# A change to a kernel

A Trainium2 kernel in raw Bass. Each change is traced through the code before it is run; then its result is given, and at the end why.

## The inputs

From the reference program:

~~~python
kernel_name = 'mk_flamingo_gated_d1_seqx_r8_b203c1'
~~~

The reference program's inputs, by name, type and shape:

~~~text
x: float32 [8, 128, 256]
ctx_2048: float32 [8, 128, 256]
g_xattn: float32 [1]
g_ffn: float32 [1]
L0_ffn_w1: float32 [1024, 256]
L0_ffn_b1: float32 [1024]
L0_ffn_w2: float32 [256, 1024]
L0_ffn_b2: float32 [256]
~~~

## The kernel

This version passes the check below.

~~~python
from contextlib import ExitStack
import concourse.bass as bass
from concourse import mybir
F32 = mybir.dt.float32
F32R = mybir.dt.float32r
BF16 = mybir.dt.bfloat16
ALU = mybir.AluOpType
ACT = mybir.ActivationFunctionType
P = 128
def flamingo_gated_block(
    nc: bass.Bass,
    x: bass.AP,
    ctx_kv: bass.AP,
    g_xattn: bass.AP,
    g_ffn: bass.AP,
    w1: bass.AP,
    b1: bass.AP,
    w2: bass.AP,
    b2: bass.AP,
    out: bass.AP,
):
    B, D, N = x.shape
    F = w1.shape[0]
    NC = N // P
    FC = F // P
    TOKENS = B * D
    PAIRS = B // 2
    HALF_W = FC // 2
    UNIT = 512
    GROUPS = [(0, 2), (2, 4), (4, 8)]
    units = []
    first_unit = []
    for a, b in GROUPS:
        first_unit.append(len(units))
        slots = UNIT // ((b - a) * D)
        units += [(a, b, range(j, j + slots)) for j in range(0, FC, slots)]
    NU = len(units)
    SM_SCALE = float(D) ** -0.5
    LN_EPS = 1e-5
    QUANT_EPS = 1e-8
    HALF_MEAN = 0.5 / (F * N)
    assert D == P and N == 2 * P and F % (2 * P) == 0 and all((b - a) * D <= UNIT for a, b in GROUPS)
    with ExitStack() as stack:
        def sb(name, shape, dt=F32):
            return stack.enter_context(nc.sbuf_tensor(name, shape, dt))
        def sem(name):
            return stack.enter_context(nc.semaphore(name))
        x_sb = sb("x_sb", [P, B, N])
        c_sb = sb("c_sb", [P, B, N])
        w1_sb = sb("w1_sb", [P, FC, N])
        w2_sb = sb("w2_sb", [P, NC, F])
        b1_sb = sb("b1_sb", [P, FC])
        b2_sb = sb("b2_sb", [P, N])
        gates = sb("gates", [P, 2])
        ident = sb("ident", [P, P])
        ident16 = sb("ident16", [P, P], BF16)
        ones = sb("ones", [P, P])
        neg_half = sb("neg_half", [P, B])
        stats1 = sb("stats1", [P, B, 6])
        mv1 = sb("mv1", [P, B, 2])
        var1 = sb("var1", [P, B])
        rstd1 = sb("rstd1", [P, B])
        q_sb = sb("q_sb", [P, B, N])
        ctxT = sb("ctxT", [P, B, NC, P])
        PR = 3
        probs = sb("probs", [P, PR, NC, N])
        tg = sb("tg", [P, 2])
        x1 = sb("x1", [P, B, N])
        stats2 = sb("stats2", [P, B, 6])
        mv2 = sb("mv2", [P, B, 2])
        var2 = sb("var2", [P, B])
        rstd2 = sb("rstd2", [P, B])
        z_sb = sb("z_sb", [P, B, N])
        zT_hi = sb("zT_hi", [P, NC, TOKENS], F32R)
        zT_lo = sb("zT_lo", [P, NC, TOKENS], F32R)
        w1_abs = sb("w1_abs", [P, F * N // P])
        row_abs = sb("row_abs", [P, 2, 2])
        thr = sb("thr", [P, 2])
        large = sb("large", [P, F * N // P], BF16)
        t1 = sb("t1", [P, FC, N], BF16)
        t2 = sb("t2", [P, NC, F], BF16)
        w_sign = sb("w_sign", [P, 2, F * N // P], BF16)
        w1T = sb("w1T", [P, FC, NC, P], F32R)
        w2T = sb("w2T", [P, FC, N], F32R)
        GR = 3
        act = sb("act", [P, GR, UNIT])
        act_hi = sb("act_hi", [P, NU, UNIT], F32R)
        act_lo = sb("act_lo", [P, NU, UNIT], F32R)
        b2g = sb("b2g", [P, N])
        x1b = x_sb
        out_sb = q_sb
        banks = [stack.enter_context(nc.psum_tensor(f"bank{i}", [P, 512], F32)) for i in range(8)]
        score_ps = [banks[0], banks[1]]
        pv_ps = [banks[2], banks[3]]
        tr_ps = [banks[4], banks[5]]
        z_ps = [banks[6], banks[7], banks[6], banks[4]]
        mean_ps = [banks[7], banks[6]]
        wt_ps = [banks[4], banks[5], banks[5], banks[4]]
        h_ps = [banks[0], banks[1], banks[2], banks[3]]
        NH = len(h_ps)
        o_ps = [banks[6], banks[7]]
        x_loads = [(0, 1), (1, 2), (2, 4), (4, 8)]
        load_of = [next(i for i, (a, b) in enumerate(x_loads) if a <= n < b) for n in range(B)]
        x_in = [sem(f"x_in{i}") for i in range(len(x_loads))]
        c_in = [sem(f"c_in{i}") for i in range(len(x_loads))]
        w1_in, w2_in = sem("w1_in"), sem("w2_in")
        g1_in, g2_in, b1_in, b2_in = sem("g1_in"), sem("g2_in"), sem("b1_in"), sem("b2_in")
        ident_zero, ident_one, ident_ready, const_ready = (
            sem("ident_zero"), sem("ident_one"), sem("ident_ready"), sem("const_ready"))
        stats1_done, mv1_done, var1_done, rstd1_done, q_done = (
            sem("stats1_done"), sem("mv1_done"), sem("var1_done"), sem("rstd1_done"), sem("q_done"))
        ctx_tr, ctxT_done = sem("ctx_tr"), sem("ctxT_done")
        scores_done, probs_done, pv_done = sem("scores_done"), sem("probs_done"), sem("pv_done")
        tg_done, x1_done = sem("tg_done"), sem("x1_done")
        stats2_done, mv2_done, var2_done, rstd2_done, z_done = (
            sem("stats2_done"), sem("mv2_done"), sem("var2_done"), sem("rstd2_done"), sem("z_done"))
        z_tr, zhi_done, zlo_done = sem("z_tr"), sem("zhi_done"), sem("zlo_done")
        abs_done, mean_done, thr_done = sem("abs_done"), sem("mean_done"), sem("thr_done")
        sign_done, large_done, tern_done = sem("sign_done"), sem("large_done"), sem("tern_done")
        tern2_done = sem("tern2_done")
        hi2_done = sem("hi2_done")
        w_tr, wT_done = sem("w_tr"), sem("wT_done")
        h_done, act_done, hi_done, lo_done = sem("h_done"), sem("act_done"), sem("hi_done"), sem("lo_done")
        b2g_done, x1b_done, o_done, out_done, stored = (
            sem("b2g_done"), sem("x1b_done"), sem("o_done"), sem("out_done"), sem("stored"))
        x_dram = x.rearrange("b d n -> d b n")
        c_dram = ctx_kv.rearrange("b d n -> d b n")
        out_dram = out.rearrange("b d n -> d b n")
        w1_dram = w1.rearrange("(p j) n -> p j n", j=FC)
        b1_dram = b1.rearrange("(p j) -> p j", j=FC)
        w2_dram = w2.rearrange("(c p) f -> p c f", p=P)
        WCOLS = F * N // P
        w1_flat = w1_sb[:, :, :].rearrange("p j n -> p (j n)")
        w2_flat = w2_sb[:, :, :].rearrange("p c f -> p (c f)")
        t1_flat = t1[:, :, :].rearrange("p j n -> p (j n)")
        t2_flat = t2[:, :, :].rearrange("p c f -> p (c f)")
        HI_ON_VECTOR = [u for u in range(NU) if len(units[u][2]) > 1]
        hi_count = [sum(v not in HI_ON_VECTOR for v in range(u + 1)) for u in range(NU)]
        w_flat = [w1_flat, w2_flat]
        abs_flat = [w1_abs[:, :], w1_flat]
        block = stack.enter_context(nc.Block())
        @block.sync
        def _(sp):
            def load_batches(i):
                a, b = x_loads[i]
                sp.dma_start(x_sb[:, a:b, :], x_dram[:, a:b, :]).then_inc(x_in[i], 16)
                sp.dma_start(c_sb[:, a:b, :], c_dram[:, a:b, :]).then_inc(c_in[i], 16)
            load_batches(0)
            load_batches(1)
            load_batches(2)
            load_batches(3)
            sp.dma_start(w1_sb[:, :, :], w1_dram).then_inc(w1_in, 16)
            sp.dma_start(w2_sb[:, :, :], w2_dram).then_inc(w2_in, 16)
            sp.dma_start(b1_sb[:, :], b1_dram).then_inc(b1_in, 16)
            sp.dma_start(b2_sb[:, :], b2.partition_broadcast(P)).then_inc(b2_in, 16)
            for b in range(B):
                sp.wait_ge(out_done, b + 1)
                sp.dma_start(out_dram[:, b, :], out_sb[:, b, :]).then_inc(stored, 16)
            sp.wait_ge(stored, 16 * B)
        @block.gpsimd
        def _(pool):
            nc.gpsimd.memset(ident[:, :], 0.0).then_inc(ident_zero, 1)
            nc.gpsimd.memset(neg_half[:, :], -0.5).then_inc(const_ready, 1)
            pool.wait_ge(ident_zero, 1)
            nc.gpsimd.affine_select(out=ident[:, :], in_=ident[:, :], compare_op=ALU.not_equal, fill=1.0,
                                    base=0, pattern=[[-1, P]], channel_multiplier=1).then_inc(ident_one, 1)
            pool.dma_start(gates[:, 0:1], g_xattn.partition_broadcast(P)).then_inc(g1_in, 16)
            pool.dma_start(gates[:, 1:2], g_ffn.partition_broadcast(P)).then_inc(g2_in, 16)
            def rstd(mv, var, r, mv_sem, var_sem, r_sem, a, b):
                pool.wait_ge(mv_sem, b)
                nc.gpsimd.tensor_scalar(var[:, a:b], mv[:, a:b, 1], LN_EPS, None, ALU.add).then_inc(var_sem, b - a)
                pool.wait_ge(var_sem, b)
                pool.wait_ge(const_ready, 1)
                nc.gpsimd.tensor_tensor(r[:, a:b], var[:, a:b], neg_half[:, a:b], ALU.pow).then_inc(r_sem, b - a)
            for a, b in ((0, 1), (1, 2), (2, 4), (4, 8)):
                rstd(mv1, var1, rstd1, mv1_done, var1_done, rstd1_done, a, b)
            def ternary2(h):
                part = slice(h * WCOLS // 2, (h + 1) * WCOLS // 2)
                pool.wait_ge(large_done, 3 + h)
                pool.wait_ge(sign_done, 3 + h)
                nc.gpsimd.tensor_tensor(t2_flat[:, part], large[:, part], w_sign[:, 1, part],
                                        ALU.mult).then_inc(tern2_done, 1)
            for b in range(B):
                rstd(mv2, var2, rstd2, mv2_done, var2_done, rstd2_done, b, b + 1)
            ternary2(0)
            ternary2(1)
            pool.wait_ge(b2_in, 16)
            pool.wait_ge(tg_done, 1)
            nc.gpsimd.tensor_scalar(b2g[:, :], b2_sb[:, :], tg[:, 1:2], 1.0, ALU.mult, ALU.mult).then_inc(b2g_done, 1)
            pool.wait_ge(b2g_done, 1)
            for b in range(B):
                pool.wait_ge(x1_done, b + 1)
                nc.gpsimd.tensor_tensor(x1b[:, b, :], x1[:, b, :], b2g[:, :], ALU.add).then_inc(x1b_done, 1)
        @block.scalar
        def _(act_e):
            nc.scalar.preload_act_table(ACT.Sigmoid)
            def ctxT_copy(b):
                act_e.wait_ge(ctx_tr, b + 1)
                nc.scalar.activation(ctxT[:, b, :, :], tr_ps[b % 2][:, 0:N].rearrange("p (c v) -> p c v", c=NC),
                                     ACT.Copy).then_inc(ctxT_done, 1)
            def sigmoid(b):
                act_e.wait_ge(scores_done, b + 1)
                if b >= PR:
                    act_e.wait_ge(pv_done, b - PR + 1)
                nc.scalar.activation(probs[:, b % PR, :, :], score_ps[b % 2][:, :].rearrange("p (c m) -> p c m", c=NC),
                                     ACT.Sigmoid, scale=SM_SCALE).then_inc(probs_done, 1)
            def z_hi(k):
                act_e.wait_ge(z_tr, k + 1)
                nc.scalar.activation(
                    zT_hi[:, :, 2 * k * P:(2 * k + 2) * P].rearrange("p c (b t) -> p b c t", b=2),
                    z_ps[k][:, :].rearrange("p (b c t) -> p b c t", b=2, c=NC), ACT.Copy).then_inc(zhi_done, 1)
            def abs_sum(i, h):
                act_e.wait_ge((w1_in, w2_in)[i], 16)
                part = slice(h * WCOLS // 2, (h + 1) * WCOLS // 2)
                if i == 1:
                    act_e.wait_ge(sign_done, 2)
                nc.scalar.activation(abs_flat[i][:, part], w_flat[i][:, part], ACT.Abs,
                                     accum_out=row_abs[:, i, h:h + 1]).then_inc(abs_done, 1)
            def sign(i, h):
                part = slice(h * WCOLS // 2, (h + 1) * WCOLS // 2)
                nc.scalar.activation(w_sign[:, i, part], w_flat[i][:, part],
                                     ACT.Sign).then_inc(sign_done, 1)
            def wT_copy(dst, i):
                act_e.wait_ge(w_tr, i + 1)
                nc.scalar.activation(dst, wt_ps[i][:, :].bitcast(BF16), ACT.Copy).then_inc(wT_done, 1)
            def gelu(u):
                a, b, slots = units[u]
                n = (b - a) * D
                act_e.wait_ge(h_done, u + 1)
                if u == 0:
                    act_e.wait_ge(b1_in, 16)
                if u >= GR:
                    act_e.wait_ge(lo_done, u - GR + 1)
                for i, j in enumerate(slots):
                    op = nc.scalar.activation(act[:, u % GR, i * n:(i + 1) * n], h_ps[u % NH][:, i * n:(i + 1) * n],
                                              ACT.Gelu, bias=b1_sb[:, j:j + 1])
                op.then_inc(act_done, 1)
                if u not in HI_ON_VECTOR:
                    for i, j in enumerate(slots):
                        op = nc.scalar.activation(act_hi[:, u, i * n:(i + 1) * n], h_ps[u % NH][:, i * n:(i + 1) * n],
                                                  ACT.Gelu, bias=b1_sb[:, j:j + 1])
                    op.then_inc(hi_done, 1)
            for s in range(B):
                ctxT_copy(s)
                sigmoid(s)
                if s == 0:
                    act_e.wait_ge(g1_in, 16)
                    act_e.wait_ge(g2_in, 16)
                    nc.scalar.activation(tg[:, :], gates[:, :], ACT.Tanh).then_inc(tg_done, 1)
                if s in (2, 3):
                    abs_sum(0, s - 2)
                if s in (4, 5):
                    sign(0, s - 4)
                if s in (6, 7):
                    abs_sum(1, s - 6)
                if s == 5:
                    z_hi(0)
            wT_copy(w1T[:, 0:HALF_W, :, :].rearrange("p j c f -> p (j c f)"), 0)
            z_hi(1)
            wT_copy(w1T[:, HALF_W:FC, :, :].rearrange("p j c f -> p (j c f)"), 1)
            nc.scalar.preload_act_table(ACT.Gelu)
            sign(1, 0)
            gelu(0)
            sign(1, 1)
            for u in range(1, NU):
                gelu(u)
                if u == 2:
                    z_hi(2)
                if u == 4:
                    z_hi(3)
                if u in (4, 5):
                    h = u - 4
                    wT_copy(w2T[:, h * HALF_W:(h + 1) * HALF_W, :].rearrange("p j d -> p (j d)"), 2 + h)
        @block.vector
        def _(dve):
            nc.vector.memset(ones[:, :], 1.0).then_inc(const_ready, 1)
            dve.wait_ge(ident_one, 1)
            nc.vector.tensor_copy(ident16[:, :], ident[:, :]).then_inc(ident_ready, 1)
            def ln_stats(src, stats, mv, s_sem, mv_sem, b, between=None):
                nc.vector.bn_stats(stats[:, b, :], src[:, b, :]).then_inc(s_sem, 1)
                if between:
                    between()
                dve.wait_ge(s_sem, b + 1)
                nc.vector.bn_aggr(mv[:, b, :], stats[:, b, :]).then_inc(mv_sem, 1)
            def stats_x(b):
                dve.wait_ge(x_in[load_of[b]], 16)
                ln_stats(x_sb, stats1, mv1, stats1_done, mv1_done, b)
            def normed(dst, src, mv, r, r_sem, d_sem, b):
                dve.wait_ge(r_sem, b + 1)
                nc.vector.tensor_scalar(dst[:, b, :], src[:, b, :], mv[:, b, 0:1], r[:, b:b + 1],
                                        ALU.subtract, ALU.mult).then_inc(d_sem, 1)
            def q_of(b):
                normed(q_sb, x_sb, mv1, rstd1, rstd1_done, q_done, b)
            def residual1(b, before, between):
                if b >= 2:
                    z_of(b - 2)
                before()
                dve.wait_ge(pv_done, b + 1)
                dve.wait_ge(tg_done, 1)
                nc.vector.scalar_tensor_tensor(out=x1[:, b, :], in0=pv_ps[b % 2][:, 0:N], scalar=tg[:, 0:1],
                                               in1=x_sb[:, b, :], op0=ALU.mult, op1=ALU.add).then_inc(x1_done, 1)
                dve.wait_ge(x1_done, b + 1)
                ln_stats(x1, stats2, mv2, stats2_done, mv2_done, b, between)
            def z_of(b):
                normed(z_sb, x1, mv2, rstd2, rstd2_done, z_done, b)
            def z_lo(k):
                dve.wait_ge(zhi_done, k + 1)
                tokens = slice(2 * k * P, (2 * k + 2) * P)
                nc.vector.tensor_tensor(
                    zT_lo[:, :, tokens].rearrange("p c (b t) -> p b c t", b=2),
                    z_ps[k][:, :].rearrange("p (b c t) -> p b c t", b=2, c=NC),
                    zT_hi[:, :, tokens].bitcast(F32).rearrange("p c (b t) -> p b c t", b=2),
                    ALU.subtract).then_inc(zlo_done, 1)
            def threshold(i):
                dve.wait_ge(mean_done, i + 1)
                nc.vector.tensor_scalar(thr[:, i:i + 1], mean_ps[i][:, 0:1], HALF_MEAN, 0.5 * QUANT_EPS,
                                        ALU.mult, ALU.max).then_inc(thr_done, 1)
            def mask(i, h):
                part = slice(h * WCOLS // 2, (h + 1) * WCOLS // 2)
                dve.wait_ge(thr_done, i + 1)
                if i == 1:
                    dve.wait_ge(tern_done, h + 1)
                nc.vector.tensor_scalar(large[:, part], abs_flat[i][:, part], thr[:, i:i + 1], None,
                                        ALU.is_gt).then_inc(large_done, 1)
            def ternary1(h):
                part = slice(h * WCOLS // 2, (h + 1) * WCOLS // 2)
                dve.wait_ge(large_done, h + 1)
                dve.wait_ge(sign_done, h + 1)
                nc.vector.tensor_tensor(t1_flat[:, part], large[:, part], w_sign[:, 0, part],
                                        ALU.mult).then_inc(tern_done, 1)
            def act_rest(u):
                dve.wait_ge(act_done, u + 1)
                if u in HI_ON_VECTOR:
                    nc.vector.tensor_copy(act_hi[:, u, :], act[:, u % GR, :]).then_inc(hi2_done, 1)
                    dve.wait_ge(hi2_done, HI_ON_VECTOR.index(u) + 1)
                else:
                    dve.wait_ge(hi_done, hi_count[u])
                nc.vector.tensor_tensor(act_lo[:, u, :], act[:, u % GR, :], act_hi[:, u, :].bitcast(F32),
                                        ALU.subtract).then_inc(lo_done, 1)
            def residual2(b):
                dve.wait_ge(o_done, b + 1)
                dve.wait_ge(x1b_done, b + 1)
                nc.vector.scalar_tensor_tensor(out=out_sb[:, b, :], in0=o_ps[b % 2][:, 0:N], scalar=tg[:, 1:2],
                                               in1=x1b[:, b, :], op0=ALU.mult, op1=ALU.add).then_inc(out_done, 1)
            stats_x(0)
            stats_x(1)
            q_of(0)
            stats_x(2)
            q_of(1)
            stats_x(3)
            stats_x(4)
            q_of(2)
            q_of(3)
            for b in range(5, B):
                stats_x(b)
            for b in range(4, B):
                q_of(b)
            def before(b):
                if b == 3:
                    mask(0, 1)
                    ternary1(0)
                if b == 4:
                    ternary1(1)
            def between(b):
                if b == 2:
                    threshold(0)
                    mask(0, 0)
                if b == 5:
                    threshold(1)
                    mask(1, 0)
                if b in (4, 5):
                    z_lo(b - 4)
                if b == 6:
                    mask(1, 1)
            for b in range(B):
                residual1(b, lambda: before(b), lambda: between(b))
            z_of(B - 2)
            z_of(B - 1)
            for u in range(NU):
                act_rest(u)
                if u == 1:
                    z_lo(2)
                if u == 3:
                    z_lo(3)
                if u == 10:
                    residual2(0)
                if u == 13:
                    residual2(1)
            for b in range(2, B):
                residual2(b)
        @block.tensor
        def _(pe):
            def ctx_transposes(b):
                pe.wait_ge(c_in[load_of[b]], 16)
                if b >= 2:
                    pe.wait_ge(ctxT_done, b - 1)
                for c in range(NC):
                    mm = nc.tensor.transpose(tr_ps[b % 2][:, c * P:(c + 1) * P], c_sb[:, b, c * P:(c + 1) * P],
                                             ident[:, :])
                mm.then_inc(ctx_tr, 1)
            def scores(b):
                pe.wait_ge(q_done, b + 1)
                if b >= 2:
                    pe.wait_ge(probs_done, b - 1)
                for c in range(NC):
                    mm = nc.tensor.matmul(score_ps[b % 2][:, c * N:(c + 1) * N], q_sb[:, b, c * P:(c + 1) * P],
                                          c_sb[:, b, :], start=True, stop=True)
                mm.then_inc(scores_done, 1)
            def pv(b):
                pe.wait_ge(ctxT_done, b + 1)
                pe.wait_ge(probs_done, b + 1)
                if b >= 2:
                    pe.wait_ge(x1_done, b - 1)
                for c in range(NC):
                    mm = nc.tensor.matmul(pv_ps[b % 2][:, 0:N], ctxT[:, b, c, :], probs[:, b % PR, c, :],
                                          start=(c == 0), stop=(c == NC - 1))
                mm.then_inc(pv_done, 1)
            def z_transposes(k):
                pe.wait_ge(z_done, 2 * k + 2)
                if k == 1:
                    pe.wait_ge(thr_done, 1)
                if k == 2:
                    pe.wait_ge(thr_done, 2)
                if k == 3:
                    pe.wait_ge(wT_done, 1)
                for b in range(2):
                    for c in range(NC):
                        mm = nc.tensor.transpose(z_ps[k][:, (2 * b + c) * P:(2 * b + c + 1) * P],
                                                 z_sb[:, 2 * k + b, c * P:(c + 1) * P], ident[:, :])
                mm.then_inc(z_tr, 1)
            def mean(i):
                pe.wait_ge(abs_done, 2 * i + 2)
                pe.wait_ge(const_ready, 2)
                if i == 1:
                    pe.wait_ge(zlo_done, 1)
                for h in range(2):
                    mm = nc.tensor.matmul(mean_ps[i][:, 0:1], ones[:, :], row_abs[:, i, h:h + 1], start=(h == 0),
                                          stop=(h == 1))
                mm.then_inc(mean_done, 1)
            def w1_transposes(h):
                pe.wait_ge(tern_done, h + 1)
                pe.wait_ge(ctxT_done, B - 1 + h)
                for j in range(HALF_W):
                    for c in range(NC):
                        mm = nc.tensor.transpose(wt_ps[h][:, :].bitcast(BF16)[:, (j * NC + c) * P:(j * NC + c + 1) * P],
                                                 t1[:, h * HALF_W + j, c * P:(c + 1) * P], ident16[:, :])
                mm.then_inc(w_tr, 1)
            def w2_transposes(h):
                pe.wait_ge(tern2_done, 2)
                pe.wait_ge(wT_done, 2)
                if h == 1:
                    pe.wait_ge(zlo_done, 4)
                by_slot = t2[:, :, :].rearrange("p c (f j) -> p c j f", j=FC)
                for j in range(HALF_W):
                    for c in range(NC):
                        mm = nc.tensor.transpose(
                            wt_ps[2 + h][:, :].bitcast(BF16)[:, (j * NC + c) * P:(j * NC + c + 1) * P],
                            by_slot[:, c, h * HALF_W + j, :], ident16[:, :])
                mm.then_inc(w_tr, 1)
            def up(u):
                a, b, slots = units[u]
                n = (b - a) * D
                pe.wait_ge(zlo_done, b // 2)
                pe.wait_ge(wT_done, 1 + slots[-1] // HALF_W)
                if u >= NH:
                    pe.wait_ge(act_done, u - NH + 1)
                    if u - NH not in HI_ON_VECTOR:
                        pe.wait_ge(hi_done, hi_count[u - NH])
                elif u < 2:
                    pe.wait_ge(probs_done, B)
                else:
                    pe.wait_ge(x1_done, B + u - 3)
                for i, j in enumerate(slots):
                    for c in range(NC):
                        for k, part in enumerate((zT_hi, zT_lo)):
                            mm = nc.tensor.matmul(h_ps[u % NH][:, i * n:(i + 1) * n], w1T[:, j, c, :],
                                                  part[:, c, a * D:b * D],
                                                  start=(c == 0 and k == 0), stop=(c == NC - 1 and k == 1))
                mm.then_inc(h_done, 1)
            def down(b):
                g = next(i for i, (a, e) in enumerate(GROUPS) if a <= b < e)
                a, e = GROUPS[g]
                n = (e - a) * D
                last = first_unit[g + 1] if g + 1 < len(GROUPS) else NU
                pe.wait_ge(lo_done, last)
                if b == 0:
                    pe.wait_ge(wT_done, 4)
                    pe.wait_ge(zlo_done, 3)
                if b >= 2:
                    pe.wait_ge(out_done, b - 1)
                for j in range(FC):
                    u, i = divmod(j * n, UNIT)
                    at = i + (b - a) * D
                    for k, part in enumerate((act_hi, act_lo)):
                        mm = nc.tensor.matmul(o_ps[b % 2][:, 0:N], part[:, first_unit[g] + u, at:at + D], w2T[:, j, :],
                                              start=(j == 0 and k == 0), stop=(j == FC - 1 and k == 1))
                mm.then_inc(o_done, 1)
            pe.wait_ge(ident_one, 1)
            for s in range(B):
                ctx_transposes(s)
                scores(s)
                if s >= 2:
                    pv(s - 2)
                if s == 4:
                    mean(0)
                if s == 5:
                    z_transposes(0)
            pe.wait_ge(ident_ready, 1)
            w1_transposes(0)
            pv(B - 2)
            mean(1)
            w1_transposes(1)
            z_transposes(1)
            pv(B - 1)
            order = [("up", 0), ("up", 1), ("up", 2), ("z", 2), ("up", 3), ("up", 4), ("z", 3), ("up", 5), ("w2", 0),
                     ("w2", 1), ("up", 6), ("up", 7), ("down", 0), ("up", 8), ("up", 9), ("down", 1), ("up", 10),
                     ("up", 11), ("up", 12), ("down", 2), ("up", 13), ("up", 14), ("up", 15), ("down", 3), ("down", 4),
                     ("down", 5), ("down", 6), ("down", 7)]
            for what, i in order:
                {"up": up, "down": down, "z": z_transposes, "w2": w2_transposes}[what](i)
_INS = ["x", "ctx_2048", "g_xattn", "g_ffn", "L0_ffn_w1", "L0_ffn_b1", "L0_ffn_w2", "L0_ffn_b2"]
def kernel(**inputs):
    import numpy as np
    import concourse.bacc as bacc
    from concourse.bass_utils import run_bass_kernel_spmd
    nc = bacc.Bacc("TRN2", target_bir_lowering=False, num_devices=1)
    arrays, args = {}, []
    for name in _INS:
        a = np.ascontiguousarray(inputs[name])
        arrays[f"in_{name}"] = a
        args.append(nc.dram_tensor(f"in_{name}", a.shape, mybir.dt.from_np(a.dtype), kind="ExternalInput").ap())
    shape = inputs["x"].shape
    args.append(nc.dram_tensor("out_x", shape, F32, kind="ExternalOutput").ap())
    flamingo_gated_block(nc, *args)
    r = run_bass_kernel_spmd(nc, [arrays], core_ids=[0])
    return r.results[0]["out_x"]
~~~

## The check

Each version is built for the chip and then run in the instruction-level simulator with its race detector on. The run must end, and the outputs must be finite and agree with the reference within bounds. A version can fail by a data race, a semaphore race, a deadlock, NaN or inf, wrong values, a read of memory that it has not written, or a refusal by the build. The simulator fills memory that was never written with NaN and refuses most reads of bytes that still belong to an earlier tile. The race detector takes semaphore waits and drains, with what follows from them, as order. Queue order serves between TensorE's matmuls and transposes, except in the row-tile case below; on another engine it does not order a compute instruction's write after an earlier compute instruction's read, whatever the distance. It also counts as data races, when nothing orders them, two engines on one PSUM bank and 32-partition quadrant, reads included; two matmuls from different row tiles of one tiling mode into one bank and quadrant; and two Pool instructions in which different Q7 cores both read or both write the same 16 partitions, the cores being counted from each operand's start partition. A wait on an engine's compute instruction covers its earlier compute instructions. Most reads of SBUF or PSUM bytes last written under another tensor's name are refused, padding included.

## Change 1, to the kernel above

~~~diff
--- before.py
+++ after.py
@@ -27,6 +27,8 @@
     PAIRS = B // 2
     HALF_W = FC // 2
     UNIT = 512
+    Q_ON_POOL = 4
+    Z_ON_POOL = 6
     GROUPS = [(0, 2), (2, 4), (4, 8)]
     units = []
     first_unit = []
@@ -38,6 +40,7 @@
     SM_SCALE = float(D) ** -0.5
     LN_EPS = 1e-5
     QUANT_EPS = 1e-8
+    WARM_UPS = 8
     HALF_MEAN = 0.5 / (F * N)
     assert D == P and N == 2 * P and F % (2 * P) == 0 and all((b - a) * D <= UNIT for a, b in GROUPS)
     with ExitStack() as stack:
@@ -56,9 +59,11 @@
         ident16 = sb("ident16", [P, P], BF16)
         ones = sb("ones", [P, P])
         neg_half = sb("neg_half", [P, B])
+        warm = sb("warm", [P, UNIT], BF16)
         stats1 = sb("stats1", [P, B, 6])
         mv1 = sb("mv1", [P, B, 2])
         var1 = sb("var1", [P, B])
+        neg_mean1 = sb("neg_mean1", [P, B])
         rstd1 = sb("rstd1", [P, B])
         q_sb = sb("q_sb", [P, B, N])
         ctxT = sb("ctxT", [P, B, NC, P])
@@ -69,6 +74,7 @@
         stats2 = sb("stats2", [P, B, 6])
         mv2 = sb("mv2", [P, B, 2])
         var2 = sb("var2", [P, B])
+        neg_mean2 = sb("neg_mean2", [P, B])
         rstd2 = sb("rstd2", [P, B])
         z_sb = sb("z_sb", [P, B, N])
         zT_hi = sb("zT_hi", [P, NC, TOKENS], F32R)
@@ -93,7 +99,7 @@
         score_ps = [banks[0], banks[1]]
         pv_ps = [banks[2], banks[3]]
         tr_ps = [banks[4], banks[5]]
-        z_ps = [banks[6], banks[7], banks[6], banks[4]]
+        z_ps = [banks[6], banks[7], banks[6], banks[5]]
         mean_ps = [banks[7], banks[6]]
         wt_ps = [banks[4], banks[5], banks[5], banks[4]]
         h_ps = [banks[0], banks[1], banks[2], banks[3]]
@@ -105,8 +111,8 @@
         c_in = [sem(f"c_in{i}") for i in range(len(x_loads))]
         w1_in, w2_in = sem("w1_in"), sem("w2_in")
         g1_in, g2_in, b1_in, b2_in = sem("g1_in"), sem("g2_in"), sem("b1_in"), sem("b2_in")
-        ident_zero, ident_one, ident_ready, const_ready = (
-            sem("ident_zero"), sem("ident_one"), sem("ident_ready"), sem("const_ready"))
+        warm_zero, ident_zero, ident_one, ident_ready, const_ready = (
+            sem("warm_zero"), sem("ident_zero"), sem("ident_one"), sem("ident_ready"), sem("const_ready"))
         stats1_done, mv1_done, var1_done, rstd1_done, q_done = (
             sem("stats1_done"), sem("mv1_done"), sem("var1_done"), sem("rstd1_done"), sem("q_done"))
         ctx_tr, ctxT_done = sem("ctx_tr"), sem("ctxT_done")
@@ -114,10 +120,12 @@
         tg_done, x1_done = sem("tg_done"), sem("x1_done")
         stats2_done, mv2_done, var2_done, rstd2_done, z_done = (
             sem("stats2_done"), sem("mv2_done"), sem("var2_done"), sem("rstd2_done"), sem("z_done"))
+        neg1_done, neg2_done, q_pool, z_pool = sem("neg1_done"), sem("neg2_done"), sem("q_pool"), sem("z_pool")
         z_tr, zhi_done, zlo_done = sem("z_tr"), sem("zhi_done"), sem("zlo_done")
         abs_done, mean_done, thr_done = sem("abs_done"), sem("mean_done"), sem("thr_done")
         sign_done, large_done, tern_done = sem("sign_done"), sem("large_done"), sem("tern_done")
         tern2_done = sem("tern2_done")
+        tern2v_done = sem("tern2v_done")
         hi2_done = sem("hi2_done")
         w_tr, wT_done = sem("w_tr"), sem("wT_done")
         h_done, act_done, hi_done, lo_done = sem("h_done"), sem("act_done"), sem("hi_done"), sem("lo_done")
@@ -172,18 +180,30 @@
                 pool.wait_ge(var_sem, b)
                 pool.wait_ge(const_ready, 1)
                 nc.gpsimd.tensor_tensor(r[:, a:b], var[:, a:b], neg_half[:, a:b], ALU.pow).then_inc(r_sem, b - a)
-            for a, b in ((0, 1), (1, 2), (2, 4), (4, 8)):
-                rstd(mv1, var1, rstd1, mv1_done, var1_done, rstd1_done, a, b)
+            def normed(dst, src, mv, neg_mean, r, neg_sem, r_sem, d_sem, a, b):
+                nc.gpsimd.tensor_scalar(neg_mean[:, a:b], mv[:, a:b, 0], -1.0, 1.0, ALU.mult,
+                                        ALU.mult).then_inc(neg_sem, b - a)
+                pool.wait_ge(r_sem, b)
+                for n in range(a, b):
+                    pool.wait_ge(neg_sem, b - Q_ON_POOL if neg_sem is neg1_done else b)
+                    nc.gpsimd.tensor_scalar(dst[:, n, :], src[:, n, :], neg_mean[:, n:n + 1], r[:, n:n + 1],
+                                            ALU.add, ALU.mult).then_inc(d_sem, 1)
             def ternary2(h):
                 part = slice(h * WCOLS // 2, (h + 1) * WCOLS // 2)
                 pool.wait_ge(large_done, 3 + h)
                 pool.wait_ge(sign_done, 3 + h)
                 nc.gpsimd.tensor_tensor(t2_flat[:, part], large[:, part], w_sign[:, 1, part],
                                         ALU.mult).then_inc(tern2_done, 1)
-            for b in range(B):
+            for a, b in ((0, 1), (1, 2), (2, 4), (4, 8)):
+                rstd(mv1, var1, rstd1, mv1_done, var1_done, rstd1_done, a, b)
+            normed(q_sb, x_sb, mv1, neg_mean1, rstd1, neg1_done, rstd1_done, q_pool, Q_ON_POOL, B)
+            for b in range(Z_ON_POOL):
                 rstd(mv2, var2, rstd2, mv2_done, var2_done, rstd2_done, b, b + 1)
-            ternary2(0)
-            ternary2(1)
+                normed(z_sb, x1, mv2, neg_mean2, rstd2, neg2_done, rstd2_done, z_pool, b, b + 1)
+            for b in range(Z_ON_POOL, B):
+                if b == B - 1:
+                    ternary2(0)
+                rstd(mv2, var2, rstd2, mv2_done, var2_done, rstd2_done, b, b + 1)
             pool.wait_ge(b2_in, 16)
             pool.wait_ge(tg_done, 1)
             nc.gpsimd.tensor_scalar(b2g[:, :], b2_sb[:, :], tg[:, 1:2], 1.0, ALU.mult, ALU.mult).then_inc(b2g_done, 1)
@@ -247,32 +267,35 @@
                     act_e.wait_ge(g1_in, 16)
                     act_e.wait_ge(g2_in, 16)
                     nc.scalar.activation(tg[:, :], gates[:, :], ACT.Tanh).then_inc(tg_done, 1)
-                if s in (2, 3):
-                    abs_sum(0, s - 2)
-                if s in (4, 5):
-                    sign(0, s - 4)
+                if s in (3,):
+                    abs_sum(0, 0)
+                    abs_sum(0, 1)
+                if s == 4:
+                    sign(0, 0)
+                if s == 5:
+                    sign(0, 1)
+                    z_hi(0)
                 if s in (6, 7):
                     abs_sum(1, s - 6)
-                if s == 5:
-                    z_hi(0)
+            sign(1, 0)
             wT_copy(w1T[:, 0:HALF_W, :, :].rearrange("p j c f -> p (j c f)"), 0)
             z_hi(1)
             wT_copy(w1T[:, HALF_W:FC, :, :].rearrange("p j c f -> p (j c f)"), 1)
             nc.scalar.preload_act_table(ACT.Gelu)
-            sign(1, 0)
+            sign(1, 1)
             gelu(0)
-            sign(1, 1)
             for u in range(1, NU):
                 gelu(u)
-                if u == 2:
+                if u == 3:
                     z_hi(2)
                 if u == 4:
                     z_hi(3)
-                if u in (4, 5):
-                    h = u - 4
+                if u == 3:
+                  for h in (0, 1):
                     wT_copy(w2T[:, h * HALF_W:(h + 1) * HALF_W, :].rearrange("p j d -> p (j d)"), 2 + h)
         @block.vector
         def _(dve):
+            nc.vector.memset(warm[:, :], 0.0).then_inc(warm_zero, 1)
             nc.vector.memset(ones[:, :], 1.0).then_inc(const_ready, 1)
             dve.wait_ge(ident_one, 1)
             nc.vector.tensor_copy(ident16[:, :], ident[:, :]).then_inc(ident_ready, 1)
@@ -292,8 +315,6 @@
             def q_of(b):
                 normed(q_sb, x_sb, mv1, rstd1, rstd1_done, q_done, b)
             def residual1(b, before, between):
-                if b >= 2:
-                    z_of(b - 2)
                 before()
                 dve.wait_ge(pv_done, b + 1)
                 dve.wait_ge(tg_done, 1)
@@ -328,6 +349,12 @@
                 dve.wait_ge(sign_done, h + 1)
                 nc.vector.tensor_tensor(t1_flat[:, part], large[:, part], w_sign[:, 0, part],
                                         ALU.mult).then_inc(tern_done, 1)
+            def ternary2(h):
+                part = slice(h * WCOLS // 2, (h + 1) * WCOLS // 2)
+                dve.wait_ge(large_done, 3 + h)
+                dve.wait_ge(sign_done, 3 + h)
+                nc.vector.tensor_tensor(t2_flat[:, part], large[:, part], w_sign[:, 1, part],
+                                        ALU.mult).then_inc(tern2v_done, 1)
             def act_rest(u):
                 dve.wait_ge(act_done, u + 1)
                 if u in HI_ON_VECTOR:
@@ -353,8 +380,6 @@
             q_of(3)
             for b in range(5, B):
                 stats_x(b)
-            for b in range(4, B):
-                q_of(b)
             def before(b):
                 if b == 3:
                     mask(0, 1)
@@ -367,26 +392,30 @@
                     mask(0, 0)
                 if b == 5:
                     threshold(1)
-                    mask(1, 0)
-                if b in (4, 5):
-                    z_lo(b - 4)
-                if b == 6:
-                    mask(1, 1)
+                if b in (6, 7):
+                    mask(1, b - 6)
+                if b == 4:
+                    z_lo(0)
+                if b == 7:
+                    z_lo(1)
             for b in range(B):
                 residual1(b, lambda: before(b), lambda: between(b))
-            z_of(B - 2)
-            z_of(B - 1)
+            for b in range(Z_ON_POOL, B):
+                z_of(b)
             for u in range(NU):
                 act_rest(u)
-                if u == 1:
+                if u == 0:
+                    ternary2(1)
+                if u == 3:
                     z_lo(2)
-                if u == 3:
+                if u == 4:
+                    residual2(0)
                     z_lo(3)
-                if u == 10:
-                    residual2(0)
-                if u == 13:
+                if u == 7:
                     residual2(1)
-            for b in range(2, B):
+                if u == 11:
+                    residual2(2)
+            for b in range(3, B):
                 residual2(b)
         @block.tensor
         def _(pe):
@@ -399,7 +428,10 @@
                                              ident[:, :])
                 mm.then_inc(ctx_tr, 1)
             def scores(b):
-                pe.wait_ge(q_done, b + 1)
+                if b < Q_ON_POOL:
+                    pe.wait_ge(q_done, b + 1)
+                else:
+                    pe.wait_ge(q_pool, b + 1 - Q_ON_POOL)
                 if b >= 2:
                     pe.wait_ge(probs_done, b - 1)
                 for c in range(NC):
@@ -416,13 +448,16 @@
                                           start=(c == 0), stop=(c == NC - 1))
                 mm.then_inc(pv_done, 1)
             def z_transposes(k):
-                pe.wait_ge(z_done, 2 * k + 2)
+                if 2 * k < Z_ON_POOL:
+                    pe.wait_ge(z_pool, 2 * k + 2)
+                else:
+                    pe.wait_ge(z_done, 2 * k + 2 - Z_ON_POOL)
                 if k == 1:
                     pe.wait_ge(thr_done, 1)
                 if k == 2:
                     pe.wait_ge(thr_done, 2)
                 if k == 3:
-                    pe.wait_ge(wT_done, 1)
+                    pe.wait_ge(wT_done, 3)
                 for b in range(2):
                     for c in range(NC):
                         mm = nc.tensor.transpose(z_ps[k][:, (2 * b + c) * P:(2 * b + c + 1) * P],
@@ -446,10 +481,9 @@
                                                  t1[:, h * HALF_W + j, c * P:(c + 1) * P], ident16[:, :])
                 mm.then_inc(w_tr, 1)
             def w2_transposes(h):
-                pe.wait_ge(tern2_done, 2)
-                pe.wait_ge(wT_done, 2)
-                if h == 1:
-                    pe.wait_ge(zlo_done, 4)
+                pe.wait_ge(tern2_done, 1)
+                pe.wait_ge(tern2v_done, 1)
+                pe.wait_ge(wT_done, 2 - h)
                 by_slot = t2[:, :, :].rearrange("p c (f j) -> p c j f", j=FC)
                 for j in range(HALF_W):
                     for c in range(NC):
@@ -495,6 +529,9 @@
                         mm = nc.tensor.matmul(o_ps[b % 2][:, 0:N], part[:, first_unit[g] + u, at:at + D], w2T[:, j, :],
                                               start=(j == 0 and k == 0), stop=(j == FC - 1 and k == 1))
                 mm.then_inc(o_done, 1)
+            pe.wait_ge(warm_zero, 1)
+            for _ in range(WARM_UPS):
+                nc.tensor.matmul(o_ps[1][:, :], warm[:, 0:P], warm[:, :], start=True, stop=True)
             pe.wait_ge(ident_one, 1)
             for s in range(B):
                 ctx_transposes(s)
@@ -512,12 +549,24 @@
             w1_transposes(1)
             z_transposes(1)
             pv(B - 1)
-            order = [("up", 0), ("up", 1), ("up", 2), ("z", 2), ("up", 3), ("up", 4), ("z", 3), ("up", 5), ("w2", 0),
-                     ("w2", 1), ("up", 6), ("up", 7), ("down", 0), ("up", 8), ("up", 9), ("down", 1), ("up", 10),
-                     ("up", 11), ("up", 12), ("down", 2), ("up", 13), ("up", 14), ("up", 15), ("down", 3), ("down", 4),
-                     ("down", 5), ("down", 6), ("down", 7)]
-            for what, i in order:
-                {"up": up, "down": down, "z": z_transposes, "w2": w2_transposes}[what](i)
+            for u in range(4):
+                up(u)
+            z_transposes(2)
+            w2_transposes(0)
+            w2_transposes(1)
+            up(4)
+            down(0)
+            z_transposes(3)
+            for u in range(5, 8):
+                up(u)
+            down(1)
+            for u in range(8, 12):
+                up(u)
+            down(2)
+            for u in range(12, NU):
+                up(u)
+            for b in range(3, B):
+                down(b)
 _INS = ["x", "ctx_2048", "g_xattn", "g_ffn", "L0_ffn_w1", "L0_ffn_b1", "L0_ffn_w2", "L0_ffn_b2"]
 def kernel(**inputs):
     import numpy as np
~~~

### Trace

1. The hunks, in order.
 - Constants: `Q_ON_POOL = 4`, `Z_ON_POOL = 6`, `WARM_UPS = 8`.
 - New SBUF tensors: `warm`, `neg_mean1`, `neg_mean2`.
 - `z_ps[3]` moves from bank 4 to bank 5.
 - New semaphores: `warm_zero`, `neg1_done`, `neg2_done`, `q_pool`, `z_pool`, `tern2v_done`.
 - Pool: gains `normed` (q 4..7, z 0..5); keeps only `ternary2(0)`, before `rstd` of batch 7.
 - Scalar: abs, sign, `z_hi` and `wT_copy` are reordered.
 - Vector: adds the `warm` memset and `ternary2(1)`; keeps only z 6, 7; `z_lo`, masks and `residual2` move.
 - Tensor: waits split between Vector and Pool counters, new `wT_done` thresholds, warm-up matmuls into bank 7, new order of ups and downs.

2. Sizes. One `wT_copy` moves 1024 bf16 per partition = `HALF_W`*256, so FC=8, F=1024, N=256, B=8. Units 0-3 serve batches 0-1, units 4-7 batches 2-3, units 8-15 batches 4-7. `HI_ON_VECTOR` is 0..7.
 SBUF bytes: fourteen tensors of 8192 = 114688; `large`, `t1`, `t2` 12288; `probs` and `act` 12288; `act_hi` and `act_lo` 65536; `b2_sb` and `b2g` 2048; `ident`, `ident16`, `ones` 1280; small ones about 744. The sum is 208872; 1024 + 64 new bytes give 209960. The Trainium skill's SBUF page puts usable space near 208 KiB = 212992. About 3 KB remain, enough for rounding the few tiny tensors up to 32 bytes.

3. Does Pool `normed` for q wait enough? `rstd` has waited `mv1_done` 8, which follows the Vector waits on `x_in`, so `x_sb` and `mv1` are covered. `neg1_done` rises by 4 at once and the wait is `b - Q_ON_POOL` = 4. `rstd1_done` reaches 1+1+2+4 = 8. For z, `neg2_done` rises by 1 per call and the wait is b+1 in the caller's terms: 1, 2, ..., 6. Exact. Operands are fp32 SBUF with both pointer scalars fp32, and every start partition is 0, so the Q7 cores keep their own partitions.

4. Aliases. `x1b` is `x_sb`: Pool reads `x_sb[:, 4]` for q and later writes `x1b[:, 4]`. Is that write ordered after the read, given that queue order is no help? It waits `x1_done` 5, which follows `pv(4)`, `probs_done` 5, `scores(4)`, and `pe.wait_ge(q_pool, b + 1 - Q_ON_POOL)` = 1. That chain closes it; batch 7 needs `q_pool` 4 alike. `out_sb` is `q_sb`: `residual2` follows `o_done`, on a PE instruction behind all scores.

5. Warm-up. `pe.wait_ge(warm_zero, 1)` covers the bf16 memset; the output is [128,512] fp32, exactly one bank. Bank 7 is next written by `mean(0)` with start, on the same engine, and nobody reads before that. `const_ready` still has two sources; Pool's wait for 1 comes after `mv1_done`, which is behind Vector's `ones` memset, and after its own `var_sem` wait, behind its `neg_half` memset, so both increments already precede it.

6. Attention phase, by hand.
 - Vector stops in `residual1(2)` at `threshold(0)`: needs `mean(0)`, PE s=4, with `abs_done` 2 from Scalar s=3. Scalar s=3 needs `scores(3)` and `pv_done` 1. Flows.
 - `ternary1(0)` at b=3 needs `sign_done` 1 (Scalar s=4); `ternary1(1)` at b=4 needs 2 (s=5, before `z_hi(0)`).
 - `z_transposes(0)` at PE s=5 needs `z_pool` 2, from `mv2_done` 1 and 2. Vector at b=4 wants `pv(4)` (PE s=6) and `z_lo(0)` wants `z_hi(0)`: both obtainable.
 - `threshold(1)` at b=5 needs `mean(1)`: `pv(6)` before it needs `x1_done` 5, already 6; `abs_done` 4 comes at Scalar s=7; `zlo_done` 1 is done.
 - b=7: `pv(7)` follows `z_transposes(1)`, needing `z_pool` 4 and `thr_done` 1. `z_lo(1)` needs `z_hi(1)`, behind `sign(1, 0)` and `wT_copy` 0 on Scalar. Flows.

7. Could Pool's `ternary2(0)` before `rstd` of 7 hang? It needs `large_done` 3 (`mask(1, 0)` at b=6) and `sign_done` 3 (`sign(1, 0)`, after s=7). Neither needs `rstd2` 7. Vector's `z_of(7)` then gets `rstd2_done` 8, and `z_done` reaches 2 = 2*3+2-6.
 `ternary2(1)` on Vector after `act_rest(0)` needs `large_done` 4 and `sign_done` 4; `sign(1, 1)` precedes `gelu(0)`. The two halves of `t2` and `large` are disjoint, and `w2_transposes` waits both `tern2_done` 1 and `tern2v_done` 1.

8. Banks 4 and 5. Does the removed `zlo_done` 4 wait leave a hole? It guarded bank 4 while `z_ps[3]` sat there; now bank 4 was last read by `wT_copy` 0, and `w2_transposes(1)` waits `wT_done` 1. Bank 5 was last read by `wT_copy` 1; `w2_transposes(0)` waits 2. `z_transposes(3)` rewrites bank 5 after `wT_done` 3, the `wT_copy` reading `wt_ps[2]`. No overlap.
 Bank 6: `z_transposes(2)` waits `thr_done` 2, itself behind `z_lo(0)`; `down(0)` waits `zlo_done` 3. Bank 7: `down(1)` is behind that same 3, hence after `z_lo(1)`. `z_lo` waits `zhi_done`, so the two readers never meet.

9. FFN order. After `up(3)`, PE does z 2, w2 0, w2 1, `up(4)`, `down(0)`. Scalar after `gelu(3)` (needs `lo_done` 1) does `z_hi(2)`, `wT_copy` 2, 3, then `gelu(4)`, matching `z_tr` 3 and `w_tr` 3, 4. `down(0)` wants `lo_done` 4, `wT_done` 4, `zlo_done` 3: Vector supplies them at u=3.
 At u=4, `residual2(0)` wants `down(0)`, and `z_lo(3)` wants `z_hi(3)`, which follows `gelu(4)` and `z_transposes(3)`, issued right after `down(0)`. PE needs nothing from Vector there.
 Is `x1b_done` 1 available? Pool's queue is past `rstd` 7 by then.
 u=7: `residual2(1)` wants `down(1)`, after `up(7)`, which only needs `act_done` 4. `up(8)` needs `zlo_done` 4, met at u=4. `down(2)` needs `lo_done` 8 and `out_done` 1. u=11: `residual2(2)` wants `down(2)`, after `up(11)`. `up(12)` needs `act_done` 9 and `hi_done` 1. `down(4)` needs `lo_done` 16, `out_done` 3: u=11 gave the third. `down(7)` needs `out_done` 6, given by `residual2(5)` after `down(5)`. No cycle.

10. Values. `(x + (-mean)) * rstd` equals the subtract form in fp32; every z column and q batch is written exactly once: q 0-3 Vector, 4-7 Pool; z 0-5 Pool, 6-7 Vector. No uninitialised read results.

11. Weighing. No fault was found. The riskiest new access is `z_transposes(3)` into bank 5, where the w2 transposes also land; `pe.wait_ge(wT_done, 3)` closes it. The Pool write of `x1b` over its own q reads is closed by `q_pool`. Remaining doubt lies in the 3 KB of SBUF margin. The forecast is that the version passes.

Verdict before the run: it passes the check (chance of passing: 88 in 100).

### Result

The version passed the check.

## Why change 1 passed

A near version deadlocked:

~~~text
DeadlockException: Deadlock detected!
simulate(): machine quiescent with 24 timeline(s) still parked — deadlock:
  core 0 I-1053: parked on SemWait { wait: SyncWait { sync_type: semaphore, id: 96, ant_name: Some("barrier_Pool_Activation_PE_DVE_SP_gather"), wait_mode: sem_ge_imm, wait_value: Some(4), wait_reg: None }, receive_overhead_ns: 8 }
  core 0 I-293: parked on SemWait { wait: SyncWait { sync_type: semaphore, id: 152, ant_name: Some("w_tr"), wait_mode: sem_ge_imm, wait_value: Some(4), wait_reg: None }, receive_overhead_ns: 8 }
[cut]
~~~

From that version to this one:

~~~diff
--- before.py
+++ after.py
@@ -100,5 +100,5 @@
         pv_ps = [banks[2], banks[3]]
         tr_ps = [banks[4], banks[5]]
-        z_ps = [banks[6], banks[7], banks[6], banks[4]]
+        z_ps = [banks[6], banks[7], banks[6], banks[5]]
         mean_ps = [banks[7], banks[6]]
         wt_ps = [banks[4], banks[5], banks[5], banks[4]]
@@ -458,5 +458,5 @@
                     pe.wait_ge(thr_done, 2)
                 if k == 3:
-                    pe.wait_ge(wT_done, 1)
+                    pe.wait_ge(wT_done, 3)
                 for b in range(2):
                     for c in range(NC):
@@ -484,7 +484,5 @@
                 pe.wait_ge(tern2_done, 1)
                 pe.wait_ge(tern2v_done, 1)
-                pe.wait_ge(wT_done, 2)
-                if h == 1:
-                    pe.wait_ge(zlo_done, 4)
+                pe.wait_ge(wT_done, 2 - h)
                 by_slot = t2[:, :, :].rearrange("p c (f j) -> p c j f", j=FC)
                 for j in range(HALF_W):
~~~

The easiest place to break is the tensor queue, where `w2_transposes(1)` now stands ahead of `z_transposes(3)`. In the starting kernel `("z", 3)` came before both `w2` entries, so the wait on `zlo_done` 4 could be met.

The near version kept `pe.wait_ge(zlo_done, 4)` in `w2_transposes(1)`. The fourth `zlo_done` comes from `z_lo(3)`, which needs `z_hi(3)`, which needs the fourth `z_tr` from `z_transposes(3)`. That instruction is queued behind the waiting transposes, so the cycle is certain from the code. The message agrees: I-293 is parked on `w_tr` at 4, likely Scalar's `wT_copy` of index 3, whose increment `w2_transposes(1)` never gives. The cut part is not seen.

This version waits `pe.wait_ge(wT_done, 2 - h)` instead. For h = 0 that is 2, covering the `wT_copy` that last read bank 5; for h = 1 it is 1, covering the last reader of bank 4. Both counts come from Scalar before `gelu(0)`, so nothing later in the tensor queue is needed.

`z_ps[3]` moves to bank 5, and `pe.wait_ge(wT_done, 3)` holds it until the copy out of `wt_ps[2]` has completed. That copy follows `w2_transposes(0)`, already earlier in the queue.

On a chip. No chip run of this version is shown, and a pass in the simulator leaves that open.

The trace in hindsight. The forecast was right. Steps 8 and 9 decided it: step 8 finds the bank 4 and 5 readers and their `wT_done` counts, and step 9 walks the new tensor order without a cycle.

Two phrases in step 9 are false. For `down(0)`, "Vector supplies them at u=3" is wrong for `wT_done` 4, which Scalar's `wT_copy` raises; Vector supplies `lo_done` 4 and `zlo_done` 3. And `up(7)` "only needs `act_done` 4" is wrong: it also waits `zlo_done` 2 and `wT_done` 2, both met by then.

The pass settles the doubt about the roughly 3 KB of SBUF margin for this build. No step rested on left-out lines.

To carry over. When a queue reorder moves one use of a PSUM bank ahead of another on the same engine, check that each wait kept in the earlier one is not fed by the later one, and that the later one waits for the new last reader of its bank.
